# Conditional LoRA projection, then a top-two mixture-of-experts gated GELU MLP

A Trainium2 kernel in raw Bass, and a series of changes to it. Each change is traced through the code, then its result is given.

The kernel runs one program per engine, ordered against one another only by semaphores. In a first loop over NT = 8 tiles of 512 columns, PE transposes x tiles from a four-slot ring and ACT and DVE evacuate and mix them into x1t, while DVE and Pool work out the routing. DVE also gathers peaks of x1t and of the weights, from which power-of-two scales are made; ACT, DVE and Pool then split operands into fp16 high and low halves. Three matmul stages follow: shared-expert tiles, 28 expert blocks of 12 slots whose results are scattered to DRAM, and the remaining shared tiles; once the scatters are done, the expert rows are read back and added. PSUM tensors and several SBUF views are reused between phases, so a reuse by another engine rests on a counted wait.

## The inputs

The reference program's inputs, by name, type and shape:

~~~text
x: float32 [128, 32, 128]
cond_8: float32 [128, 8]
L0_cond_W_base: float32 [128, 128]
L0_cond_b_base: float32 [128]
L0_cond_As: float32 [8, 16, 128]
L0_cond_Bs: float32 [8, 128, 16]
L1_cond_skill_gate: float32 [8, 128, 512]
L1_cond_skill_up: float32 [8, 128, 512]
L1_cond_skill_down: float32 [8, 512, 128]
L1_cond_shared_gate: float32 [128, 512]
L1_cond_shared_up: float32 [128, 512]
L1_cond_shared_down: float32 [512, 128]
~~~

## The kernel

This version passes the check below. Parts that the changes do not touch are left out, as marked.

~~~python
from contextlib import ExitStack
import concourse.bass as bass
from concourse import mybir
ALU = mybir.AluOpType
ACT = mybir.ActivationFunctionType
AX = mybir.AxisListType
ET = mybir.EngineType
F16 = mybir.dt.float16
F32 = mybir.dt.float32
I32 = mybir.dt.int32
ABSMAX = bass.bass_isa.ReduceOp.absmax
ds = bass.ds
P = 128
EXPONENT_MASK = 0x7F800000
TINY = 2.0 ** -24
TOP = 14
MASKED = -3.0e38
def ceil_div(a, b):
    return -(-a // b)
class Stage:
    def __init__(self, sem, name, n, chunks, parity):
        self.n, self.parity = n, parity
        self.last_parity = (parity + n - 1) % 2
        self.gate = [sem(f"{name}_gate_{c}") for c in range(chunks)]
        self.up = [sem(f"{name}_up_{c}") for c in range(chunks)]
        self.gelu = [sem(f"{name}_gelu_{c}") for c in range(chunks)]
        self.hidden = [sem(f"{name}_hidden_{c}") for c in range(chunks)]
        self.hidden_hi = [sem(f"{name}_hidden_hi_{c}") for c in range(chunks)]
        self.hidden_lo = [sem(f"{name}_hidden_lo_{c}") for c in range(chunks)]
        self.down = sem(f"{name}_down")
        self.taken = sem(f"{name}_taken")
def lora_moe_kernel(nc, x, cond, w_base, b_base, lora_a, lora_b, skill_gate, skill_up, skill_down,
                    shared_gate, shared_up, shared_down, out):
    B, S, C = x.shape
    E, R, _ = lora_a.shape
    F = shared_gate.shape[1]
    LORA_SCALING = 32.0 / R
    MOE_SCALE = 1.0 / 12
    assert B == P and C == P and E * R == P and E == 8 and P % S == 0
    TILE = 512
    TB = TILE // S
    NT = B * S // TILE
    SUB = TILE // P
    QB = P // S
    CHUNKS = F // P
    XRING = 4
    FIRST = 5
    LATER = NT - FIRST
    GROUP = 12
    GW = GROUP * S
    GQ = GW // P
    BLOCKS = (2 * B + E * (GROUP - 1)) // GROUP
    SLOTS = BLOCKS * GROUP
    FILLS = ceil_div(B, GROUP)
    LAND = 2 * B
    WSTRIDE = 2 * F
    SP_SLOTS = GROUP - QB
    LAG = 3
    SHARED = E
    HI_TILES = (5, 6, 7)
    PEAKS = (0, 0, 1, 3, 3, 3, 4, 2)
    SQUARE_TILES = range(NT - 3, NT)
    FINALS = list(range(FIRST, NT)) + list(range(FIRST))
    STORES = [FIRST] + list(range(FIRST)) + list(range(FIRST + 1, NT))
    AHEAD = 3
    WARM_UP = 7
    assert sum(PEAKS) == 2 * E
    assert FIRST % 2 == 1 and LATER % 2 == 1 and NT % XRING == 0 and GW % P == 0
    with ExitStack() as ctx:
        def sb(name, shape, dt):
            return ctx.enter_context(nc.sbuf_tensor(name, shape, dt))
        def psum(name, shape):
            return ctx.enter_context(nc.psum_tensor(name, shape, F32))
        def sem(name):
            return ctx.enter_context(nc.semaphore(name))
        expert_out = nc.dram_tensor("expert_out", [SLOTS, S, C], F32, kind="Internal").ap()
        ps_gate = psum("ps_gate", [P, 2, TILE])
        ps_up = psum("ps_up", [P, 2, TILE])
        ps_down = psum("ps_down", [P, 2, TILE])
        ps_misc = psum("ps_misc", [P, 2, TILE])
        ps_xt, ps_lora, ps_x1 = ps_gate, ps_up, ps_down
        ident = sb("ident", [P, P], F32)
        adapter_rows = sb("adapter_rows", [E, P], F32)
# ... lines 84 to 97 left out
        lora_w = sb("lora_w", [P, B], F32)
        ring = sb("ring", [P, XRING, SUB, C], F32)
        pair = sb("pair", [P, 2, TILE], F32)
        x1t = sb("x1t", [P, B * S], F32)
        x1s = sb("x1s", [P, B, 2, S], F16)
        w32 = sb("w32", [P, 3, E + 1, F], F32)
        w16 = sb("w16", [P, 3, (E + 1) * WSTRIDE], F16)
        base = sb("base", [P, FIRST, TILE], F32)
# ... lines 106 to 116 left out
        w_col = sb("w_col", [P, 2, P], F32)
        taken_h = sb("taken_h", [P, SLOTS], F16)
        second_h = sb("second_h", [P, SLOTS], F16)
        below_h = sb("below_h", [P, 2, SLOTS], F16)
        dst_i = sb("dst_i", [1, SLOTS], I32)
        src_i = sb("src_i", [1, SLOTS], I32)
        exp_f = sb("exp_f", [1, BLOCKS], F32)
        exp_i = sb("exp_i", [1, BLOCKS], I32)
# ... lines 125 to 185 left out
        tile_peaks, peaks, peaks_all, scale_ready, units_ready = (
            sem("tile_peaks"), sem("peaks"), sem("peaks_all"), sem("scale_ready"),
            sem("units_ready"))
        down_squares = sem("down_squares")
# ... lines 190 to 193 left out
        group_scattered = [sem("group_scattered_0"), sem("group_scattered_1")]
        back_in = [sem(f"back_in_{t}") for t in range(NT)]
        back_sum, finished, stored = sem("back_sum"), sem("finished"), sem("stored")
        stage_a = Stage(sem, "first", FIRST, CHUNKS, 0)
# ... lines 198 to 203 left out
        def values(engine, ap, least, most):
            _, v = nc.values_load_multi_w_load_instructions(
                ap, engines=[engine], min_val=least, max_val=most,
                skip_runtime_bounds_check_because="the routing gives values in these bounds")
            return v
        def steps(e, n, step, peel=2):
            for k in range(peel):
                step(k, k % 2)
            turns = (n - peel) // 2
            with e.Fori(peel, peel + 2 * turns - 1, 2) as k:
                step(k, 0)
                step(k + 1, 1)
            if n % 2:
                step(n - 1, 0)
        def splits(unit, first, end):
            if not first <= unit < end:
                return range(0)
            r = share(3 * E - AHEAD, unit - first, end - first)
            return range(AHEAD + r.start, AHEAD + r.stop)
        def share(n, i, of):
            return range(n * i // of, n * (i + 1) // of)
        block = ctx.enter_context(nc.Block())
        @block.sync
        def _(sp):
            sp.dma_start(cond_sb[:], cond).then_inc(cond_in, 16)
            sp.dma_start(wb_sb, w_base).then_inc(wa_in, 16)
            sp.dma_start(la_sb, lora_a.rearrange("e r c -> (e r) c")).then_inc(wa_in, 16)
            sp.dma_start(ring[:, 0], x_dram[0]).then_inc(x_in[0], 16)
            sp.dma_start(lb_sb.rearrange("o (e r) -> o e r", e=E), lora_b.rearrange("e o r -> o e r")
                         ).then_inc(lb_in, 16)
            sp.dma_start(bias[:], b_base.rearrange("(o u) -> o u", u=1)).then_inc(bias_in, 16)
            sp.dma_start(ring[:, 1], x_dram[1]).then_inc(x_in[1], 16)
            sp.dma_start(w32[:, 0, SHARED], shared_gate).then_inc(shared_in, 16)
            sp.dma_start(w32[:, 1, SHARED], shared_up).then_inc(shared_in, 16)
            sp.dma_start(ring[:, 2], x_dram[2]).then_inc(x_in[2], 16)
            sp.dma_start(w32[:, 2, SHARED].rearrange("p (c h) -> p c h", c=CHUNKS),
                         shared_down.rearrange("(c p) h -> p c h", p=P)).then_inc(shared_in, 16)
            sp.dma_start(ring[:, 3], x_dram[3]).then_inc(x_in[3], 16)
            sp.dma_start(w32[:, 0, 0:E], skill_gate.rearrange("e h i -> h e i")).then_inc(gate_in, 16)
            for t in range(XRING, NT):
                sp.wait_ge(xt_ps, t - XRING + 1)
                sp.dma_start(ring[:, t % XRING], x_dram[t]).then_inc(x_in[t % XRING], 16)
                if t == XRING:
                    sp.dma_start(w32[:, 1, 0:E], skill_up.rearrange("e h i -> h e i")
                                 ).then_inc(up_in, 16)
            sp.dma_start(w32[:, 2, 0:E].rearrange("p e (c h) -> p (e c) h", c=CHUNKS),
                         skill_down.rearrange("e (c p) h -> p (e c) h", p=P)).then_inc(down_in, 16)
            sp.wait_ge(routed, 1)
            def scatter(k, j):
                rows = values(ET.SP, dst_i[0:1, ds(k * GROUP, SP_SLOTS)], 0, SLOTS - 1)
                sp.wait_ge(stage_b.taken, k + 1)
                for i in range(SP_SLOTS):
                    part = i % QB * S
                    sp.dma_start(expert_out[ds(rows[i], 1)].rearrange("u s c -> (u s) c"),
                                 y_sb[part:part + S, j, i // QB]).then_inc(scattered[j], 16)
            steps(sp, BLOCKS, scatter)
            for j in range(2):
                sp.wait_ge(scattered[j], 16 * SP_SLOTS * BLOCKS // 2)
                sp.wait_ge(group_scattered[j], 16 * BLOCKS // 2)
            for t in FINALS:
                for h in range(2):
                    sp.dma_start(back[:, t, h].rearrange("p (q c) -> p q c", q=SUB),
                                 rows_dram[h * NT + t]).then_inc(back_in[t], 16)
            for n, t in enumerate(STORES):
                sp.wait_ge(finished, n + 1)
                done = base[:, t] if t < FIRST else back[:, t, 0]
                sp.dma_start(out_dram[t], done.rearrange("p (q c) -> p q c", q=SUB)
                             ).then_inc(stored, 16)
            sp.wait_ge(stored, 16 * NT)
        @block.tensor
        def _(pe):
            def turn(t):
                pe.wait_ge(x_in[t % XRING], 16 * (t // XRING + 1))
                if t >= 2:
                    pe.wait_ge(xt_out, t - 1)
                for q in range(SUB):
                    mm = pe.transpose(ps_xt[:, t % 2, q * P:q * P + P], ring[:, t % XRING, q],
                                      ident[:])
                mm.then_inc(xt_ps, 1)
            pe.wait_ge(consts, 1)
            for _ in range(WARM_UP):
                pe.matmul(ps_misc[:, 0, 0:P], ones[:], ones[:], start=True, stop=True)
            pe.wait_ge(consts, 2)
            pe.wait_ge(wa_in, 2 * 16)
            pe.transpose(ps_misc[:, 1, 0:P], wb_sb, ident[:]).then_inc(w_tr, 1)
            pe.transpose(ps_misc[:, 0, 0:P], la_sb, ident[:])
            pe.wait_ge(cond_in, 16)
            pe.transpose(ps_misc[0:E, 0, P:2 * P], cond_sb[:], ident[:]).then_inc(a_tr, 1)
            turn(0)
            pe.wait_ge(a_out, 1)
            pe.wait_ge(w_out, 1)
            pe.matmul(ps_misc[:, 1, 0:B], adapter_rows[:], cond_t[:], start=True, stop=True
                      ).then_inc(lora_w_ps, 1)
            for t in range(NT):
                pe.wait_ge(xt_out, t + 1)
                if t >= 2:
# ... lines 300 to 303 left out
                if t == 0:
                    pe.wait_ge(lb_in, 16)
                    pe.transpose(ps_misc[:, 0, 0:P], lb_sb, ident[:]).then_inc(b_tr, 1)
                if t + 1 < NT:
                    turn(t + 1)
                if t == 0:
# ... lines 310 to 313 left out
                if t == 0:
# ... lines 315 to 318 left out
                    pe.matmul(ps_misc[:, 1, E:2 * E], ones[:], chosen[:], start=True, stop=True
                              ).then_inc(ranks, 1)
            pe.wait_ge(maps_ready, 1)
            pe.wait_ge(pos_ready, 1)
            pe.wait_ge(w_col_ready, 1)
            pe.matmul(ps_misc[0:1, 0, 0:SLOTS], batch_m512[:], taken_h[:], start=True, stop=False)
            pe.matmul(ps_misc[0:1, 0, 0:SLOTS], b128_h[:], second_h[:], start=False, stop=True)
            pe.matmul(ps_misc[0:1, 1, 0:SLOTS], ones_h[:], below_h[:, 0], start=True, stop=True)
            pe.wait_ge(x1_out, NT)
            pe.matmul(ps_down[:, 1, 0:SLOTS], w_col[:, 0], slot1, start=True, stop=False)
            pe.matmul(ps_down[:, 1, 0:SLOTS], w_col[:, 1], slot2, start=False, stop=True
                      ).then_inc(rows_ps, 1)
            def gate_up(st, prev, k, c, weights, moving):
                x_hi, x_lo, width = moving
# ... lines 333 to 364 left out
            def shared_weights(kind, at):
                a = SHARED * WSTRIDE + at
                return w16[:, kind, a:a + P]
            def expert_weights(offset):
                return lambda kind, at: w16[:, kind, at:][:, ds(offset, P)]
            def tile_moving(t):
                xs = x1s[:, t * TB:t * TB + TB]
                return xs[:, :, 0], xs[:, :, 1], TILE
            def block_moving(par):
                return gathered[:, par, :, 0], gathered[:, par, :, 1], GW
            def shared_down(st, k, par, c, x1_ready):
                down(st, k, par, c, shared_weights, SUB)
                if c == CHUNKS - 1:
                    pe.wait_ge(x1_ready, k + 1)
                    for q in range(SUB):
                        mm = pe.matmul(ps_down[:, par, q * P:q * P + P],
                                       x1_unit[:, par, q * P:q * P + P], ident[:],
                                       start=False, stop=True, skip_group_check=True)
                    mm.then_inc(st.down, 1)
# ... lines 384 to 431 left out
        def _(act):
            act.wait_ge(neg_max, 1)
            nc.scalar.activation(gate_e[:], cond_sb[:], ACT.Exp, bias=tmp_c[:, 1:2]).then_inc(exped, 1)
            act.wait_ge(a_tr, 1)
            nc.scalar.activation(small_t[:, 1], ps_misc[:, 0, 0:P], ACT.Copy)
            nc.scalar.activation(cond_t[:], ps_misc[0:E, 0, P:2 * P], ACT.Copy).then_inc(a_out, 1)
            def split_hi(dst, src, s, done):
                nc.scalar.activation(dst, src, ACT.Copy, scale=s).then_inc(done, 1)
            def x_hi(t):
                split_hi(x1s[:, ds(t * TB, TB), 0], x1t[:, ds(t * TILE, TILE)].rearrange(
                    "p (b s) -> p b s", s=S), scale[:, 0, 0:1], x1_hi)
            def w_hi(kind, e, which, done):
                split_hi(w16[:, kind, ds(e * WSTRIDE, F)], w32[:, kind, ds(e, 1)].rearrange(
                    "p u f -> p (u f)"), scale[:, which, kind + 1:kind + 2], done)
            for t in range(NT + 1):
                if t < NT:
                    act.wait_ge(xt_ps, t + 1)
                    if t >= 2:
                        act.wait_ge(x1_ps, t - 1)
                    nc.scalar.activation(xt[:, t % 2], ps_xt[:, t % 2], ACT.Copy).then_inc(xt_out, 1)
                if t == 0:
                    act.wait_ge(b_tr, 1)
                    nc.scalar.activation(small_t[:, 2], ps_misc[:, 0, 0:P], ACT.Copy
                                         ).then_inc(b_out, 1)
                    act.wait_ge(bias_in, 16)
                else:
                    act.wait_ge(x1_ps, t)
                    nc.scalar.activation(x1t[:, (t - 1) * TILE:t * TILE], ps_x1[:, (t - 1) % 2],
                                         ACT.Identity, bias=bias[:, 0:1]).then_inc(x1_out, 1)
                if t in HI_TILES:
                    act.wait_ge(scale_s_ready, 1)
                    kind = HI_TILES.index(t)
                    split_hi(w16[:, kind, SHARED * WSTRIDE:SHARED * WSTRIDE + F],
                             w32[:, kind, SHARED], shared_scale[:, 3, kind:kind + 1], ws_hi)
                if t in SQUARE_TILES:
                    act.wait_ge(down_in, 16)
                    for e in share(E, t - SQUARE_TILES[0], len(SQUARE_TILES)):
                        nc.scalar.activation(w16[:, 2, e * F:e * F + F], w32[:, 2, e], ACT.Square,
                                             accum_out=squares[:, e:e + 1]
                                             ).then_inc(down_squares, 1)
            nc.scalar.activation(warm[:], bias[:], ACT.Gelu_apprx_tanh)
            act.wait_ge(scale_ready, 1)
            x_hi(0)
            for i in range(AHEAD):
                w_hi(i % 3, i // 3, 1, we_hi)
            def gelu(st, prev, k, c, width, which):
                act.wait_ge(st.gate[c], k + 1)
                first = isinstance(k, int) and k == 0
                if c >= 2:
                    act.wait_ge(st.hidden[c - 2], k + 1)
                elif not first:
                    act.wait_ge(st.hidden[CHUNKS + c - 2], k)
                elif prev is not None:
                    act.wait_ge(prev.hidden[CHUNKS + c - 2], prev.n)
                nc.scalar.activation(act_g[:, c % 2, 0:width], ps_gate[:, c % 2, 0:width],
                                     ACT.Gelu_apprx_tanh, scale=g_scale[:, which:which + 1]
                                     ).then_inc(st.gelu[c], 1)
            def hidden_hi(st, prev, k, c, par, width):
                act.wait_ge(st.hidden[c], k + 1)
                if c == 0:
                    if not isinstance(k, int) or k >= 2:
                        act.wait_ge(st.down, k - 1)
                    elif k == 0 and prev is not None:
                        act.wait_ge(prev.down, prev.n - 1)
                nc.scalar.activation(hid_hi[:, par, c, 0:width], hid[:, c % 2, 0:width], ACT.Copy
                                     ).then_inc(st.hidden_hi[c], 1)
            def x1_in_units(st, k, par, t, done):
                if k >= 2:
                    act.wait_ge(st.down, k - 1)
                nc.scalar.activation(x1_unit[:, par], x1t[:, t * TILE:t * TILE + TILE], ACT.Copy,
                                     scale=y_unit[:, 0:1]).then_inc(done, 1)
            UNITS = FIRST * CHUNKS
            act.wait_ge(units_ready, 1)
            for k in range(FIRST):
                par = (stage_a.parity + k) % 2
                for c in range(CHUNKS):
                    n = k * CHUNKS + c
                    gelu(stage_a, None, k, c, TILE, 0)
                    if c >= 1:
                        hidden_hi(stage_a, None, k, c - 1, par, TILE)
                    if n % 2 == 0 and n // 2 + 1 < NT:
                        x_hi(n // 2 + 1)
                    for i in splits(n, 1, 18):
                        w_hi(i % 3, i // 3, 1, we_hi)
                hidden_hi(stage_a, None, k, CHUNKS - 1, par, TILE)
            def expert_block(k, j):
                par = (stage_b.parity + j) % 2
                for c in range(CHUNKS):
                    gelu(stage_b, stage_a, k, c, GW, 1)
                    if c >= 1:
                        hidden_hi(stage_b, stage_a, k, c - 1, par, GW)
                hidden_hi(stage_b, stage_a, k, CHUNKS - 1, par, GW)
# ... lines 524 to 533 left out
        def _(dve):
            v = nc.vector
            chain = [0]
            def link(ins):
                chain[0] += 1
                ins.then_inc(dve_chain, 1)
                dve.wait_ge(dve_chain, chain[0])
# ... lines 541 to 554 left out
            link(v.tensor_scalar(choice[:, 1], rev[:], tmp_c[:, 4:5], None, ALU.is_equal))
            v.tensor_tensor(chosen[:], choice[:, 0], choice[:, 1], ALU.add).then_inc(chosen_ready, 1)
            def softmax():
                dve.wait_ge(exped, 1)
                link(v.tensor_reduce(tmp_c[:, 5:6], gate_e[:], AX.X, ALU.add))
                link(v.reciprocal(tmp_c[:, 6:7], tmp_c[:, 5:6]))
                link(v.tensor_scalar(tmp_e[:, 2], gate_e[:], tmp_c[:, 6:7], None, ALU.mult))
                link(v.tensor_tensor(tmp_e[:, 0:2], choice[:], tmp_e[:, 2:3].broadcast_to([P, 2, E]), ALU.mult))
                link(v.tensor_reduce(tmp_c[:, 7:9], tmp_e[:, 0:2], AX.X, ALU.add))
                link(v.tensor_reduce(tmp_c[:, 9:10], tmp_c[:, 7:9], AX.X, ALU.add))
                link(v.reciprocal(tmp_c[:, 10:11], tmp_c[:, 9:10]))
                link(v.tensor_scalar(tmp_c[:, 11:13], tmp_c[:, 7:9], tmp_c[:, 10:11], None, ALU.mult))
                link(v.tensor_scalar(tmp_c[:, 13:15], tmp_c[:, 11:13], MOE_SCALE, None, ALU.mult))
                link(v.scalar_tensor_tensor(tmp_c[:, 7:9], tmp_c[:, 11:13], 1.0 - MOE_SCALE,
                                            tmp_c[:, 13:15], ALU.mult, ALU.add))
                v.tensor_scalar(w_col[:, 0], ones[:], tmp_c[:, 7:8], None, ALU.mult)
                v.tensor_scalar(w_col[:, 1], ones[:], tmp_c[:, 8:9], None, ALU.mult).then_inc(w_col_ready, 1)
            def slots():
                dve.wait_ge(ranks, 1)
                link(v.tensor_copy(tmp_e[:, 0:2].rearrange("p a e -> p (a e)"), ps_misc[:, 1, 0:2 * E]))
                link(v.tensor_tensor(tmp_fill[:], tmp_e[:, 1].rearrange("p (e u) -> p e u", u=1)
                                     .broadcast_to([P, E, FILLS]), fills[:], ALU.is_gt))
                link(v.tensor_reduce(n_blocks[:], tmp_fill[:], AX.X, ALU.add))
                link(v.tensor_tensor(tmp_ee[:], n_blocks[:].rearrange("p (u e) -> p u e", u=1)
                                     .broadcast_to([P, E, E]), upto[:], ALU.mult))
                link(v.tensor_reduce(ends[:], tmp_ee[:], AX.X, ALU.add))
                link(v.scalar_tensor_tensor(tmp_e[:, 2], n_blocks[:], -float(GROUP), ends[:], ALU.mult,
                                            ALU.add))
                link(v.tensor_tensor(place[:], tmp_e[:, 0], tmp_e[:, 2], ALU.add))
                link(v.tensor_tensor(tmp_e[:, 0:2], choice[:], place[:].rearrange("p (u e) -> p u e", u=1)
                                     .broadcast_to([P, 2, E]), ALU.mult))
                v.tensor_reduce(pos[:], tmp_e[:, 0:2], AX.X, ALU.add).then_inc(pos_ready, 1)
            dve.wait_ge(w_tr, 1)
            v.tensor_tensor(small_t[:, 0], ps_misc[:, 1, 0:P], ident[:], ALU.add).then_inc(w_out, 1)
            dve.wait_ge(lora_w_ps, 1)
            v.tensor_scalar(lora_w[:], ps_misc[:, 1, 0:B], LORA_SCALING, None, ALU.mult
                            ).then_inc(lora_w_ready, 1)
            def peak_of(x, column):
                return v.tensor_reduce(column, x, AX.X, ALU.max, apply_absolute_value=True)
            def powers(pk, pw, ip, sc):
                link(v.tensor_scalar(pk, pk, TINY, None, ALU.max))
                link(v.tensor_scalar(pw.bitcast(I32), pk.bitcast(I32), EXPONENT_MASK, None,
                                     ALU.bitwise_and))
                link(v.reciprocal(ip, pw))
                return v.tensor_scalar(sc, ip, 2.0 ** TOP, None, ALU.mult)
            def tile_peak_of(t):
                dve.wait_ge(x1_out, t + 1)
                peak_of(x1t[:, t * TILE:t * TILE + TILE], tile_peak[:, t:t + 1]
                        ).then_inc(tile_peaks, 1)
            softmax()
            dve.wait_ge(lora_w_ready, 1)
            for t in range(NT):
                dve.wait_ge(lora_ps, t + 1)
                if t >= 2:
                    dve.wait_ge(x1_ps, t - 1)
                v.tensor_tensor(mixed[:, t % 2].rearrange("p (b s) -> p b s", s=S),
                                ps_lora[:, t % 2].rearrange("p (b s) -> p b s", s=S),
                                lora_w[:, t * TB:t * TB + TB].rearrange("p (b u) -> p b u", u=1)
                                .broadcast_to([P, TB, S]), ALU.mult).then_inc(lora_mixed, 1)
                if t >= 1:
                    tile_peak_of(t - 1)
                if t == 1:
                    slots()
                if t == 2:
                    dve.wait_ge(shared_in, 3 * 16)
                    peak_of(w32[:, :, SHARED], peak[:, 0, 1:4]).then_inc(peaks_s, 1)
                if t == 4:
                    dve.wait_ge(peaks_all_s, 1)
                    powers(*(shared_scale[:, i] for i in range(4))).then_inc(scale_s_ready, 1)
                for n in range(sum(PEAKS[:t]), sum(PEAKS[:t + 1])):
                    dve.wait_ge(gate_in if n < E else up_in, 16)
                    peak_of(w32[:, n // E, n % E], weight_peak[:, n:n + 1]).then_inc(tile_peaks, 1)
            tile_peak_of(NT - 1)
            dve.wait_ge(tile_peaks, NT + 2 * E)
            v.tensor_reduce(peak[:, 0, 0:1], tile_peak[:], AX.X, ALU.max)
            v.tensor_reduce(peak[:, 1, 1:3], weight_peak[:].rearrange("p (k e) -> p k e", e=E), AX.X,
                            ALU.max)
            dve.wait_ge(down_squares, E)
            link(v.tensor_reduce(tmp_c[:, 15:16], squares[:], AX.X, ALU.add))
            root = peak[:, 1, 3:4].bitcast(I32)
            link(v.tensor_scalar(root, tmp_c[:, 15:16].bitcast(I32), 1, None, ALU.arith_shift_right))
            link(v.tensor_scalar(root, root, float(127 << 22), None, ALU.add))
            v.tensor_copy(peak[:, 1, 0:1], peak[:, 0, 0:1]).then_inc(peaks, 1)
            dve.wait_ge(rows_ps, 1)
            dve.wait_ge(maps_ready, 1)
            v.tensor_copy(row_z, ps_misc[0:1, 0, 0:SLOTS])
            v.scalar_tensor_tensor(row_a, ps_misc[0:1, 1, 0:SLOTS], -1.0, land_id, ALU.mult, ALU.add)
            def scales():
                pw, ip = (lambda i: p2[:, :, i]), (lambda i: ip2[:, :, i])
                wk = [work[:, :, i] for i in range(4)]
                v.scalar_tensor_tensor(g_scale[:], pw(0), 2.0 ** (-2 * TOP), pw(1), ALU.mult, ALU.mult)
                v.scalar_tensor_tensor(u_scale[:], ip(0), 2.0 ** (-2 * TOP - 3), ip(1),
                                       ALU.mult, ALU.mult)
                v.scalar_tensor_tensor(wk[1], pw(0), 2.0 ** (3 - TOP), pw(3), ALU.mult, ALU.mult)
                link(v.tensor_tensor(wk[2], pw(0), pw(2), ALU.mult))
                link(v.tensor_tensor(wk[3], wk[2], pw(1), ALU.mult))
                link(v.tensor_tensor(y_scale[:], wk[1], wk[3], ALU.mult))
                return v.reciprocal(y_unit[:], y_scale[:])
            dve.wait_ge(peaks_all, 1)
            powers(*(a[:].rearrange("p w k -> p (w k)") for a in (peak_all, p2, ip2, scale))
                   ).then_inc(scale_ready, 1)
            dve.wait_ge(scale_ready, 1)
            def lo(dst, src, s, hi, done):
                v.scalar_tensor_tensor(dst, src, s, hi, ALU.mult, ALU.subtract).then_inc(done, 1)
            def x_lo(t):
                b = ds(t * TB, TB)
                dve.wait_ge(x1_hi, t + 1)
                lo(x1s[:, b, 1], x1t[:, ds(t * TILE, TILE)].rearrange("p (b s) -> p b s", s=S),
                   scale[:, 0, 0:1], x1s[:, b, 0], x1_lo)
            def w_lo(i):
                e, kind = divmod(i, 3)
                dve.wait_ge(we_hi, i + 1)
                lo(w16[:, kind, e * WSTRIDE + F:e * WSTRIDE + 2 * F], w32[:, kind, e],
                   scale[:, 1, kind + 1:kind + 2], w16[:, kind, e * WSTRIDE:e * WSTRIDE + F], we_lo)
            x_lo(0)
            scales().then_inc(units_ready, 1)
            dve.wait_ge(units_ready, 1)
            v.tensor_copy(w_slot, ps_down[:, 1, 0:SLOTS]).then_inc(rows_out, 1)
            for i in range(AHEAD):
                w_lo(i)
# ... lines 675 to 687 left out
            def hidden_lo(st, k, c, par, width):
                dve.wait_ge(st.hidden_hi[c], k + 1)
                v.tensor_tensor(hid_lo[:, par, c, 0:width], hid[:, c % 2, 0:width],
                                hid_hi[:, par, c, 0:width], ALU.subtract
                                ).then_inc(st.hidden_lo[c], 1)
            def stage_start(prev):
                for c in range(CHUNKS - 2, CHUNKS):
                    dve.wait_ge(prev.hidden_hi[c], prev.n)
                    dve.wait_ge(prev.hidden_lo[c], prev.n)
            def take_base(k, par):
                dve.wait_ge(stage_a.down, k + 1)
                v.tensor_scalar(base[:, ds(k, 1)].rearrange("p u n -> p (u n)"), ps_down[:, par],
                                y_scale[:, 0:1], None, ALU.mult).then_inc(stage_a.taken, 1)
            def x1_in_units(k, par):
                if k >= 2:
                    dve.wait_ge(stage_a.down, k - 1)
                v.tensor_scalar(x1_unit[:, par], x1t[:, k * TILE:k * TILE + TILE], y_unit[:, 0:1],
                                None, ALU.mult).then_inc(x1_unit_a, 1)
            def slot_rows():
                link(v.tensor_scalar(row_c, row_z, 512.0, None, ALU.add))
                link(v.scalar_tensor_tensor(row_c, row_z, 0.0, row_c, ALU.is_lt, ALU.mult))
                link(v.scalar_tensor_tensor(row_a, row_z, 0.0, row_a, ALU.is_ge, ALU.mult))
            def slot_batches():
                link(v.tensor_tensor(row_c, row_c, row_a, ALU.add))
                link(v.tensor_copy(dst_i[:], row_c))
                v.tensor_scalar(src_i[:], dst_i[:], B - 1, None, ALU.bitwise_and).then_inc(dst_row, 1)
                v.tensor_scalar(token_i[:], token_i[:], S - 1, None, ALU.bitwise_and)
            def block_experts():
                link(v.tensor_tensor(cmp_b, block_slot[:], ends[0:1, 0:E - 1].rearrange(
                    "p (u e) -> p u e", u=1).broadcast_to([1, BLOCKS, E - 1]), ALU.is_ge))
                link(v.tensor_reduce(exp_f[:], cmp_b, AX.X, ALU.add))
                v.tensor_scalar(exp_i[:], exp_f[:], float(WSTRIDE), None, ALU.mult)
            def token_weights():
                link(v.tensor_tensor(
                    w_slot.rearrange("p (n j) -> p n j", j=QB),
                    w_slot.rearrange("p (n j) -> p n j", j=QB),
                    quarter[:].rearrange("p (u j) -> p u j", u=1).broadcast_to([P, BLOCKS * GQ, QB]),
                    ALU.mult))
                link(v.tensor_reduce(slot_w[:], w_slot.rearrange("p (n j) -> p n j", j=QB), AX.X,
                                     ALU.add))
                link(v.tensor_scalar(slot_w[:], slot_w[:], y_scale[:, 1:2], None, ALU.mult))
            def token_rows():
                dve.wait_ge(dst_all, 1)
                cols = tmp_cols.rearrange("p (k j) -> p k j", j=QB)
                link(v.tensor_tensor(
                    cols, ps_misc[:, 0, 0:SLOTS].rearrange("p (k s) -> p k s", s=GROUP)[:, :, SP_SLOTS:],
                    quarter[:].rearrange("p (u j) -> p u j", u=1).broadcast_to([P, BLOCKS, QB]),
                    ALU.mult))
                link(v.tensor_reduce(tmp_cols2, cols, AX.X, ALU.add))
                link(v.tensor_scalar(tmp_cols2, tmp_cols2, float(S), None, ALU.mult))
                v.tensor_tensor(dst_token[:], tmp_cols2, token_i[:].broadcast_to([P, BLOCKS]),
                                ALU.add).then_inc(routed, 1)
            UNITS = FIRST * CHUNKS
            for k in range(FIRST):
# ... lines 742 to 763 left out
            def take_block(k, j, par):
                dve.wait_ge(stage_b.down, k + 1)
                if not isinstance(k, int) or k >= 2:
                    dve.wait_ge(scattered[j], (k - j) * (8 * SP_SLOTS))
                    dve.wait_ge(group_scattered[j], (k - j) * 8)
                v.tensor_tensor(y_sb[:, j], ps_down[:, par, 0:GW].rearrange(
                    "p (q c) -> p q c", q=GQ), slot_w[:, ds(k * GQ, GQ)].rearrange(
                        "p (q u) -> p q u", u=1).broadcast_to([P, GQ, C]), ALU.mult
                    ).then_inc(stage_b.taken, 1)
# ... lines 773 to 785 left out
            def take_out(k, par):
                dve.wait_ge(stage_c.down, k + 1)
                dve.wait_ge(back_sum, k + 1)
                tile = back[:, FIRST + k, 0]
                v.scalar_tensor_tensor(tile, ps_down[:, par], y_scale[:, 0:1], tile, ALU.mult,
                                       ALU.add).then_inc(finished, 1)
            stage_start(stage_b)
            for k in range(LATER):
# ... lines 794 to 804 left out
            for t in range(FIRST):
                dve.wait_ge(back_sum, LATER + t + 1)
                v.tensor_tensor(base[:, t], base[:, t], back[:, t, 0], ALU.add
                                ).then_inc(finished, 1)
            for k in range(LATER - 2, LATER):
                take_out(k, (stage_c.parity + k) % 2)
        @block.gpsimd
        def _(pool):
            g = nc.gpsimd
            chain = [0]
            def link(ins):
                chain[0] += 1
                ins.then_inc(pool_chain, 1)
                pool.wait_ge(pool_chain, chain[0])
            g.memset(ones[:], 1.0).then_inc(consts, 1)
            link(g.memset(ident[:], 0.0))
# ... lines 821 to 833 left out
            link(g.memset(before_me[:], 1.0))
            g.affine_select(out=before_me[:], in_=before_me[:], compare_op=ALU.is_gt, fill=0.0, base=0,
                            pattern=[[1, P]], channel_multiplier=-1).then_inc(consts2, 1)
            g.iota(token_i[:], pattern=[[0, 1]], base=0, channel_multiplier=1)
            g.memset(ones_h[:], 1.0)
            g.memset(b128_h[:], float(B))
            g.iota(batch_m512[:], pattern=[[0, 1]], base=-512, channel_multiplier=1,
                   allow_small_or_imprecise_dtypes=True)
            g.iota(slot_id, pattern=[[1, SLOTS]], base=0, **iota)
            g.iota(land_id, pattern=[[1, SLOTS]], base=LAND, **iota)
            g.iota(block_slot[:], pattern=[[GROUP, BLOCKS], [0, E - 1]], base=0, **iota)
            link(g.memset(quarter[:], 1.0))
            link(g.affine_select(out=quarter[:], in_=quarter[:], compare_op=ALU.is_ge, fill=0.0, base=0,
                                 pattern=[[-S, QB]], channel_multiplier=1))
            link(g.affine_select(out=quarter[:], in_=quarter[:], compare_op=ALU.is_ge, fill=0.0,
                                 base=S - 1, pattern=[[S, QB]], channel_multiplier=-1))
            pool.wait_ge(pos_ready, 1)
            g.tensor_scalar(slot1, slot_id, pos[:, 0:1], None, ALU.is_equal)
            g.tensor_scalar(slot2, slot_id, pos[:, 1:2], None, ALU.is_equal)
            g.tensor_scalar(below_h[:, 0], slot_id, pos[:, 0:1], None, ALU.is_gt)
            link(g.tensor_scalar(below_h[:, 1], slot_id, pos[:, 1:2], None, ALU.is_gt))
            pool.wait_ge(peaks_s, 1)
            g.partition_all_reduce(shared_scale[:, 0], peak[:, 0, 1:4], P, ABSMAX
                                   ).then_inc(peaks_all_s, 1)
            g.tensor_tensor(taken_h[:], slot1, slot2, ALU.add)
            g.tensor_copy(second_h[:], slot2)
            g.tensor_tensor(below_h[:, 0], below_h[:, 0], below_h[:, 1], ALU.add).then_inc(maps_ready, 1)
            pool.wait_ge(scale_s_ready, 1)
            for kind in range(3):
                at = SHARED * WSTRIDE
                if kind > 0:
                    pool.wait_ge(ws_lo, kind)
                link(g.tensor_tensor(x_scaled, w32[:, kind, SHARED],
                                     shared_scale[:, 3, kind:kind + 1].broadcast_to([P, F]), ALU.mult))
                pool.wait_ge(ws_hi, kind + 1)
                g.tensor_tensor(w16[:, kind, at + F:at + 2 * F], x_scaled, w16[:, kind, at:at + F],
                                ALU.subtract).then_inc(ws_lo, 1)
            pool.wait_ge(peaks, 1)
            g.partition_all_reduce(peak_all[:].rearrange("p w k -> p (w k)"),
                                   peak[:].rearrange("p w k -> p (w k)"), P, ABSMAX
                                   ).then_inc(peaks_all, 1)
            pool.wait_ge(scale_ready, 1)
            UNITS = FIRST * CHUNKS
            XLO_UNITS = (3, 5, 7, 9, 11)
            def x_lo(t):
                pool.wait_ge(x1_lo, t)
                link(g.tensor_tensor(x_scaled, x1t[:, t * TILE:t * TILE + TILE],
                                     scale[:, 0, 0:1].broadcast_to([P, TILE]), ALU.mult))
                pool.wait_ge(x1_hi, t + 1)
                b = slice(t * TB, t * TB + TB)
                g.tensor_tensor(x1s[:, b, 1], x_scaled.rearrange("p (b s) -> p b s", s=S),
                                x1s[:, b, 0], ALU.subtract).then_inc(x1_lo, 1)
            def gather(k, par, first, count, taken=None):
                src = values(ET.Pool, src_i[0:1, ds(k * GROUP + first, count)], 0, B - 1)
                for i in range(count):
                    if i == count - 1 and taken is not None:
                        pool.wait_ge(stage_b.taken, taken + 1)
                    cp = g.tensor_copy(
                        gathered[:, par, first + i].rearrange("p h s -> p (h s)"),
                        x1s[:, ds(src[i], 1)].rearrange("p u h s -> p (u h s)"))
                if first + count == GROUP:
                    cp.then_inc(slots_in, 1)
            for k in range(FIRST):
                par = (stage_a.parity + k) % 2
                for c in range(CHUNKS):
                    n = k * CHUNKS + c
                    pool.wait_ge(stage_a.hidden_hi[c], k + 1)
                    g.tensor_tensor(hid_lo[:, par, c], hid[:, c % 2], hid_hi[:, par, c], ALU.subtract
                                    ).then_inc(stage_a.hidden_lo[c], 1)
                    if n in XLO_UNITS:
                        x_lo(3 + XLO_UNITS.index(n))
                    if n == UNITS - 5:
                        pool.wait_ge(routed, 1)
                        pool.wait_ge(x1_hi, NT)
                        pool.wait_ge(x1_lo, NT)
                    if UNITS - 5 <= n < UNITS - 2:
                        a = (n - UNITS + 5) * QB
                        gather(0, stage_b.parity, a, QB)
            def set_offsets(k, j):
                if not isinstance(k, int) or k >= 2:
                    pool.wait_ge(group_scattered[j], (k - j) * 8)
                g.tensor_copy(dst_now[:, j:j + 1], dst_token[:, ds(k, 1)]).then_inc(offsets_set, 1)
                pool.wait_ge(offsets_set, k + 1)
            def scatter(j):
                g.indirect_dma_start(
                    expert_out.rearrange("r s c -> (r s) c"),
                    bass.IndirectOffsetOnAxis(ap=dst_now[:, j:j + 1], axis=0),
                    y_sb[:, j, GQ - 1], None).then_inc(group_scattered[j], 16)
            def gather_block(k, j):
                if isinstance(k, int) and k < LAG:
                    if k >= 2:
                        pool.wait_ge(stage_b.up[CHUNKS - 1], k - 1)
                    if k > 0:
                        gather(k, (stage_b.parity + j) % 2, 0, GROUP)
                    return
                set_offsets(k - LAG, (j - LAG) % 2)
                pool.wait_ge(stage_b.up[CHUNKS - 1], k - 1)
                gather(k, (stage_b.parity + j) % 2, 0, GROUP, k - LAG)
                scatter((j - LAG) % 2)
            steps(pool, BLOCKS, gather_block, LAG + 3)
            for k in range(BLOCKS - LAG, BLOCKS):
                set_offsets(k, k % 2)
                pool.wait_ge(stage_b.taken, k + 1)
                scatter(k % 2)
            for t in FINALS:
                pool.wait_ge(back_in[t], 2 * 16)
                g.tensor_tensor(back[:, t, 0], back[:, t, 0], back[:, t, 1], ALU.add
                                ).then_inc(back_sum, 1)
    return nc
_INS = ["x", "cond_8", "L0_cond_W_base", "L0_cond_b_base", "L0_cond_As", "L0_cond_Bs",
        "L1_cond_skill_gate", "L1_cond_skill_up", "L1_cond_skill_down", "L1_cond_shared_gate",
        "L1_cond_shared_up", "L1_cond_shared_down"]
_OUT = ((128, 32, 128), "float32")
def kernel(**inputs):
# ... lines 948 to 953 left out
    for name in _INS:
        a = _np.ascontiguousarray(inputs[name])
        arrays[f"in_{name}"] = a
        args.append(nc.dram_tensor(f"in_{name}", a.shape, _mybir.dt.from_np(a.dtype),
                                   kind="ExternalInput").ap())
    out = nc.dram_tensor("out_0", _OUT[0], _mybir.dt.from_np(_np.dtype(_OUT[1])),
# ... lines 960 to 964 left out
~~~

## The check

Each version is built for the chip and then run in the instruction-level simulator with its race detector on. The run must end, and the outputs must be finite and agree with the reference within bounds. A version can fail by a data race (a PSUM bank conflict among them), a semaphore race, a deadlock, NaN or inf, wrong values, a read of memory that it has not written, or a refusal by the build. The simulator fills memory that was never written with NaN and refuses most reads of bytes that still belong to an earlier tile.

## Change 1, to the kernel above

~~~diff
--- before.py
+++ after.py
@@ -246,8 +246,10 @@
                 if t == XRING:
                     sp.dma_start(w32[:, 1, 0:E], skill_up.rearrange("e h i -> h e i")
                                  ).then_inc(up_in, 16)
-            sp.dma_start(w32[:, 2, 0:E].rearrange("p e (c h) -> p (e c) h", c=CHUNKS),
-                         skill_down.rearrange("e (c p) h -> p (e c) h", p=P)).then_inc(down_in, 16)
+                if t == XRING + 1:
+                    sp.dma_start(w32[:, 2, 0:E].rearrange("p e (c h) -> p (e c) h", c=CHUNKS),
+                                 skill_down.rearrange("e (c p) h -> p (e c) h", p=P)
+                                 ).then_inc(down_in, 16)
             sp.wait_ge(routed, 1)
             def scatter(k, j):
                 rows = values(ET.SP, dst_i[0:1, ds(k * GROUP, SP_SLOTS)], 0, SLOTS - 1)
~~~

The change moves the skill_down load into w32[:, 2, 0:E] from after the ring loop into its turn t == XRING + 1, where the xt_ps wait is at 2. Two things are to be checked: whether every earlier access to the bytes of w32[:, 2, 0:E] is finished once xt_ps reaches 2, and whether down_in reaches 16 only with skill_down landed before ACT's squares read it.

SP's ring turn waits `sp.wait_ge(xt_ps, t - XRING + 1)`; with XRING = 4, turn 5 waits for 2, and since 5 < NT = 8 the load is issued once. PE raises xt_ps on the last transpose of each `turn`, so 2 means that `turn(1)` has finished. SP's earlier loads into w32 go to kinds 0 and 1 or to index SHARED = 8, outside these bytes. The views wb_sb, la_sb and lb_sb are read by PE transposes issued before `turn(1)`, the one of lb_sb at t == 0 just ahead of it. The Trainium skill's page "TensorE: Matmul & The Clock Gate" states that matmuls start and complete in program order, so those reads are over, wherever the views lie.

The moved load alone in SP's list carries `.then_inc(down_in, 16)`, and a DMA's full 16 arrives only with all its data landed. ACT runs `act.wait_ge(down_in, 16)` ahead of its squares in each of turns 5, 6 and 7. SP's ring turns 6 and 7 still wait only for xt_ps at 3 and 4, so nothing waits on the load too early.

Verdict: it passes the check.

Result: the version passed the check.

## Change 2, to the kernel above

~~~diff
--- before.py
+++ after.py
@@ -57,9 +57,9 @@
     SP_SLOTS = GROUP - QB
     LAG = 3
     SHARED = E
-    HI_TILES = (5, 6, 7)
+    HI_TILES = (6, 7, 8)
     PEAKS = (0, 0, 1, 3, 3, 3, 4, 2)
-    SQUARE_TILES = range(NT - 3, NT)
+    SQUARE_TILES = range(NT - 2, NT + 1)
     FINALS = list(range(FIRST, NT)) + list(range(FIRST))
     STORES = [FIRST] + list(range(FIRST)) + list(range(FIRST + 1, NT))
     AHEAD = 3
~~~

The change moves HI_TILES and SQUARE_TILES one turn later in ACT's loop, so that both end at turn NT. Two things are to be checked: whether the ACT turns in SQUARE_TILES still give down_squares all E increments before DVE reads squares, and whether the ws_hi increments still come in the order in which Pool waits for them, with no cycle through scale_s_ready.

ACT's loop is `for t in range(NT + 1)`, with t from 0 to 8, and SQUARE_TILES becomes 6, 7, 8. `share(E, t - SQUARE_TILES[0], len(SQUARE_TILES))` gives e = 0, 1 in turn 6, e = 2, 3, 4 in turn 7 and e = 5, 6, 7 in turn 8. That is 2 + 3 + 3 = 8 activations, each filling its own column of squares and adding 1 to down_squares. DVE's `dve.wait_ge(down_squares, E)` asks for 8 before it reads squares, so all columns are complete.

HI_TILES gives kinds 0, 1, 2 in turns 6, 7, 8, so ws_hi passes 1, 2, 3 as Pool waits for `kind + 1`. DVE raises scale_s_ready at t == 4, after lora_ps 5, x1_out 4 and peaks_all_s 1. ACT supplies xt_out 5 and x1_out 4 in turn 4; Pool's reduction needs pos_ready from DVE's t == 1 and peaks_s from t == 2. All of that precedes ACT's wait in turn 6. Pool's later wait for peaks needs down_squares from turns 6 to 8, where ACT waits on no ws_lo, so no circle forms.

Verdict: it passes the check.

Result: the version passed the check.

## Change 3, on top of change 1

~~~diff
--- before.py
+++ after.py
@@ -57,9 +57,9 @@
     SP_SLOTS = GROUP - QB
     LAG = 3
     SHARED = E
-    HI_TILES = (5, 6, 7)
+    HI_TILES = (6, 7, 8)
     PEAKS = (0, 0, 1, 3, 3, 3, 4, 2)
-    SQUARE_TILES = range(NT - 3, NT)
+    SQUARE_TILES = range(NT - 2, NT + 1)
     FINALS = list(range(FIRST, NT)) + list(range(FIRST))
     STORES = [FIRST] + list(range(FIRST)) + list(range(FIRST + 1, NT))
     AHEAD = 3
@@ -465,7 +465,7 @@
                     kind = HI_TILES.index(t)
                     split_hi(w16[:, kind, SHARED * WSTRIDE:SHARED * WSTRIDE + F],
                              w32[:, kind, SHARED], shared_scale[:, 3, kind:kind + 1], ws_hi)
-                if t in SQUARE_TILES:
+                if t >= SQUARE_TILES[0]:
                     act.wait_ge(down_in, 16)
                     for e in share(E, t - SQUARE_TILES[0], len(SQUARE_TILES)):
                         nc.scalar.activation(w16[:, 2, e * F:e * F + F], w32[:, 2, e], ACT.Square,
@@ -620,7 +620,7 @@
                 if t == 2:
                     dve.wait_ge(shared_in, 3 * 16)
                     peak_of(w32[:, :, SHARED], peak[:, 0, 1:4]).then_inc(peaks_s, 1)
-                if t == 4:
+                if t == 5:
                     dve.wait_ge(peaks_all_s, 1)
                     powers(*(shared_scale[:, i] for i in range(4))).then_inc(scale_s_ready, 1)
                 for n in range(sum(PEAKS[:t]), sum(PEAKS[:t + 1])):
@@ -854,6 +854,9 @@
             g.tensor_scalar(slot2, slot_id, pos[:, 1:2], None, ALU.is_equal)
             g.tensor_scalar(below_h[:, 0], slot_id, pos[:, 0:1], None, ALU.is_gt)
             link(g.tensor_scalar(below_h[:, 1], slot_id, pos[:, 1:2], None, ALU.is_gt))
+            g.tensor_tensor(taken_h[:], slot1, slot2, ALU.add)
+            g.tensor_copy(second_h[:], slot2)
+            g.tensor_tensor(below_h[:, 0], below_h[:, 0], below_h[:, 1], ALU.add).then_inc(maps_ready, 1)
             pool.wait_ge(peaks_s, 1)
             g.partition_all_reduce(shared_scale[:, 0], peak[:, 0, 1:4], P, ABSMAX
                                    ).then_inc(peaks_all_s, 1)
~~~

The change shifts HI_TILES, SQUARE_TILES and the scale_s_ready step one turn later, and adds the three taken_h, second_h and below_h instructions before Pool's peaks_s wait, keeping the existing three. Two things are to be checked: whether below_h[:, 0] is final when PE passes its wait for maps_ready at 1, and whether scale_s_ready at t == 5 needs nothing from ACT behind its wait at turn 6.

Ahead of the peaks_s wait, Pool writes taken_h and second_h and adds below_h[:, 1] into below_h[:, 0], raising maps_ready to 1. The same three lines still stand behind the first `g.partition_all_reduce`, and there below_h[:, 0] gains below_h[:, 1] again. PE's `pe.wait_ge(maps_ready, 1)` passes on the first set, so below_h[:, 0] is not final.

At t == 5 DVE needs lora_ps 6 and x1_out 5. ACT raises xt_out 6 and x1_out 5 in turn 5, before its wait in turn 6, so that place holds.

The break comes earlier in the repeated set, at its first line, `g.tensor_tensor(taken_h[:], slot1, slot2, ALU.add)`. Between the two writes of taken_h Pool waits only for peaks_s, which DVE raises at t == 2 without knowing of the first write. No wait of Pool's covers the first write, so the two writes race. Each core stores its own equal sums twice, harmless on a chip; the doubled below_h, issued later, is the fault that can corrupt slot rows.

Verdict: it fails with a data race.

Result: the version failed with a data race.

~~~text
RaceCondition: Single-core race (core 0)
WRITE(taken_h) without proper synchronization with prior op WRITE(taken_h) which is Pool instruction #32, but this WRITE is only synchronized with Pool instructions through #31.
Prior Instruction I-3325 :  PL TensorTensor wait:S[pool_chain]>=9 out=[dt.float16@taken_h_set:[[336, 128], [1, 336]]] in=[dt.float32@hid_set:[[1024, 128], [1, 336]], dt.float32@hid_set+512:[[1024, 128], [1, 336]]] op=AluOpType.add 
Current Instruction I-3330 :  PL TensorTensor out=[dt.float16@taken_h_set:[[336, 128], [1, 336]]] in=[dt.float32@hid_set:[[1024, 128], [1, 336]], dt.float32@hid_set+512:[[1024, 128], [1, 336]]] op=AluOpType.add 
~~~

## Change 4, on top of change 1

~~~diff
--- before.py
+++ after.py
@@ -57,9 +57,9 @@
     SP_SLOTS = GROUP - QB
     LAG = 3
     SHARED = E
-    HI_TILES = (5, 6, 7)
+    HI_TILES = (6, 7, 8)
     PEAKS = (0, 0, 1, 3, 3, 3, 4, 2)
-    SQUARE_TILES = range(NT - 3, NT)
+    SQUARE_TILES = range(NT - 2, NT + 1)
     FINALS = list(range(FIRST, NT)) + list(range(FIRST))
     STORES = [FIRST] + list(range(FIRST)) + list(range(FIRST + 1, NT))
     AHEAD = 3
@@ -465,7 +465,7 @@
                     kind = HI_TILES.index(t)
                     split_hi(w16[:, kind, SHARED * WSTRIDE:SHARED * WSTRIDE + F],
                              w32[:, kind, SHARED], shared_scale[:, 3, kind:kind + 1], ws_hi)
-                if t in SQUARE_TILES:
+                if t >= SQUARE_TILES[0]:
                     act.wait_ge(down_in, 16)
                     for e in share(E, t - SQUARE_TILES[0], len(SQUARE_TILES)):
                         nc.scalar.activation(w16[:, 2, e * F:e * F + F], w32[:, 2, e], ACT.Square,
@@ -620,7 +620,7 @@
                 if t == 2:
                     dve.wait_ge(shared_in, 3 * 16)
                     peak_of(w32[:, :, SHARED], peak[:, 0, 1:4]).then_inc(peaks_s, 1)
-                if t == 4:
+                if t == 5:
                     dve.wait_ge(peaks_all_s, 1)
                     powers(*(shared_scale[:, i] for i in range(4))).then_inc(scale_s_ready, 1)
                 for n in range(sum(PEAKS[:t]), sum(PEAKS[:t + 1])):
@@ -854,12 +854,12 @@
             g.tensor_scalar(slot2, slot_id, pos[:, 1:2], None, ALU.is_equal)
             g.tensor_scalar(below_h[:, 0], slot_id, pos[:, 0:1], None, ALU.is_gt)
             link(g.tensor_scalar(below_h[:, 1], slot_id, pos[:, 1:2], None, ALU.is_gt))
+            g.tensor_tensor(taken_h[:], slot1, slot2, ALU.add)
+            g.tensor_copy(second_h[:], slot2)
+            g.tensor_tensor(below_h[:, 0], below_h[:, 0], below_h[:, 1], ALU.add).then_inc(maps_ready, 1)
             pool.wait_ge(peaks_s, 1)
             g.partition_all_reduce(shared_scale[:, 0], peak[:, 0, 1:4], P, ABSMAX
                                    ).then_inc(peaks_all_s, 1)
-            g.tensor_tensor(taken_h[:], slot1, slot2, ALU.add)
-            g.tensor_copy(second_h[:], slot2)
-            g.tensor_tensor(below_h[:, 0], below_h[:, 0], below_h[:, 1], ALU.add).then_inc(maps_ready, 1)
             pool.wait_ge(scale_s_ready, 1)
             for kind in range(3):
                 at = SHARED * WSTRIDE
~~~

The change shifts HI_TILES, SQUARE_TILES and the scale_s_ready step one turn later, and moves the taken_h, second_h and below_h instructions before Pool's peaks_s wait. Two things are to be checked: whether slot1, slot2 and both halves of below_h are complete before the moved instructions read them, and whether scale_s_ready at t == 5 needs nothing from ACT behind its wait at turn 6.

slot1, slot2 and below_h[:, 0] are written by three `g.tensor_scalar` lines, and below_h[:, 1] by a fourth inside `link`. `link` puts an increment of pool_chain on that fourth instruction and waits for it. The increment comes when all eight cores have finished it, and each core takes its share of the instructions in order, so the first three are complete too. The moved lines follow that wait directly. They are now the only writes of taken_h and second_h and the only in-place addition to below_h[:, 0], and maps_ready rises once, to 1, on the last of them. Their inputs are complete.

At t == 5 DVE waits for lora_ps 6, x1_ps 4, x1_out 5 through `tile_peak_of(4)`, and peaks_all_s 1. ACT raises xt_out 6 for PE's sixth tile and x1_out 5 in its turn 5, one turn before its wait for scale_s_ready. Pool's reduction needs pos_ready from DVE's t == 1 and peaks_s from t == 2. DVE therefore raises scale_s_ready with ACT held in turn 6, and turns 6, 7 and 8 give ws_hi 1, 2 and 3 and all 8 increments of down_squares.

Verdict: it passes the check.

Result: the version passed the check.

## Change 5, to the kernel above

~~~diff
--- before.py
+++ after.py
@@ -858,6 +858,9 @@
             g.tensor_tensor(taken_h[:], slot1, slot2, ALU.add)
             g.tensor_copy(second_h[:], slot2)
             g.tensor_tensor(below_h[:, 0], below_h[:, 0], below_h[:, 1], ALU.add).then_inc(maps_ready, 1)
+            pool.wait_ge(peaks_s, 1)
+            g.partition_all_reduce(shared_scale[:, 0], peak[:, 0, 1:4], P, ABSMAX
+                                   ).then_inc(peaks_all_s, 1)
             pool.wait_ge(scale_s_ready, 1)
             for kind in range(3):
                 at = SHARED * WSTRIDE
~~~

The change adds, after the instruction that raises maps_ready, another peaks_s wait and another partition_all_reduce from peak[:, 0, 1:4] into shared_scale[:, 0]. Two things are to be checked: whether every Pool write of shared_scale[:, 0] is finished when DVE passes its wait for peaks_all_s at 1 and runs powers, and whether peak[:, 0, 1:4] stays unchanged until Pool's last read of it.

Pool now holds two `g.partition_all_reduce(shared_scale[:, 0], peak[:, 0, 1:4], P, ABSMAX` calls. Between them stand the writes of taken_h, second_h and below_h[:, 0] and a second `pool.wait_ge(peaks_s, 1)`. DVE raises peaks_s once, at t == 2, so that second wait finds 1 already and passes at once; it says nothing about the first reduction. No `link` follows the first reduction, its peaks_all_s is awaited by DVE and not by Pool, and Pool's program order is no barrier between its eight cores. The second write of shared_scale[:, 0] is therefore unordered with the first: a data race.

A second fault lies behind it. DVE passes `dve.wait_ge(peaks_all_s, 1)` on the first reduction, and `powers` clamps shared_scale[:, 0] in place while the second reduction may be writing. The clash within Pool is there however DVE is timed; DVE touches these bytes only after the first reduction and at its turn t == 4.

The input place holds: DVE's later writes to peak go to peak[:, 0, 0:1] and peak[:, 1], outside peak[:, 0, 1:4]. Both reductions thus compute equal peaks, but nothing orders their writes.

Verdict: it fails with a data race.

Result: the version failed with a data race.

~~~text
RaceCondition: Single-core race (core 0)
WRITE(shared_scale) without proper synchronization with prior op WRITE(shared_scale) which is Pool instruction #33, but this WRITE is only synchronized with Pool instructions through #31.
Prior Instruction I-3326 :  PL PartitionAllReduce wait:S[peaks_s]>=1 out=[dt.float32@shared_scale_set:[[12, 128], [1, 3]]] in=[dt.float32@peak_set+1:[[8, 128], [1, 3]]] isa_opcode=240 verify=True op_name=PartitionAllReduce _channels=128 _reduce_op=ReduceOp.absmax  update:S[peaks_all_s]++1
Current Instruction I-3331 :  PL PartitionAllReduce wait:S[peaks_s]>=1 out=[dt.float32@shared_scale_set:[[12, 128], [1, 3]]] in=[dt.float32@peak_set+1:[[8, 128], [1, 3]]] isa_opcode=240 verify=True op_name=PartitionAllReduce _channels=128 _reduce_op=ReduceOp.absmax  update:S[peaks_all_s]++1
~~~
